# A change to a kernel

A Trainium2 kernel in raw Bass. Each change is traced through the code before it is run; then its result is given, and at the end why.

## The inputs

The reference program's inputs, by name, type and shape:

~~~text
x: float32 [8, 256, 128]
ctx_512: float32 [8, 1601, 64]
L0_xattn_Wk: float32 [128, 128]
L0_xattn_bk: float32 [128]
L0_xattn_Wq: float32 [128, 128]
L0_xattn_bq: float32 [128]
L0_xattn_Wv: float32 [128, 128]
L0_xattn_bv: float32 [128]
L0_xattn_Wck: float32 [64, 128]
L0_xattn_bck: float32 [128]
L0_xattn_Wcq: float32 [128, 128]
L0_xattn_bcq: float32 [128]
L0_xattn_Wcv: float32 [64, 128]
L0_xattn_bcv: float32 [128]
L0_xattn_Wp: float32 [128, 128]
L0_xattn_bp: float32 [128]
L0_ffn_kernel: float32 [128, 128]
L0_ffn_bias: float32 [128]
L0_ffn_a: float32 [128, 16]
L0_ffn_b: float32 [16, 128]
L1_xattn_ln1_g: float32 [128]
L1_xattn_ln1_b: float32 [128]
L1_xattn_ln2_g: float32 [128]
L1_xattn_ln2_b: float32 [128]
L1_xattn_a1_wq: float32 [16, 128, 32]
L1_xattn_a1_wk: float32 [16, 128, 32]
L1_xattn_a1_wv: float32 [16, 128, 32]
L1_xattn_a1_li1_w: float32 [512, 128]
L1_xattn_a1_li1_b: float32 [128]
L1_xattn_a1_lnx_g: float32 [128]
L1_xattn_a1_lnx_b: float32 [128]
L1_xattn_a1_lny_g: float32 [128]
L1_xattn_a1_lny_b: float32 [128]
L1_xattn_a1_ln3_g: float32 [128]
L1_xattn_a1_ln3_b: float32 [128]
L1_xattn_a1_li2_w: float32 [128, 512]
L1_xattn_a1_li2_b: float32 [512]
L1_xattn_a1_li3_w: float32 [512, 128]
L1_xattn_a1_li3_b: float32 [128]
L1_xattn_a2_wq: float32 [16, 128, 32]
L1_xattn_a2_wk: float32 [16, 64, 32]
L1_xattn_a2_wv: float32 [16, 64, 32]
L1_xattn_a2_li1_w: float32 [512, 128]
L1_xattn_a2_li1_b: float32 [128]
L1_xattn_a2_lnx_g: float32 [128]
L1_xattn_a2_lnx_b: float32 [128]
L1_xattn_a2_lny_g: float32 [64]
L1_xattn_a2_lny_b: float32 [64]
L1_xattn_a2_ln3_g: float32 [128]
L1_xattn_a2_ln3_b: float32 [128]
L1_xattn_a2_li2_w: float32 [128, 512]
L1_xattn_a2_li2_b: float32 [512]
L1_xattn_a2_li3_w: float32 [512, 128]
L1_xattn_a2_li3_b: float32 [128]
L1_ffn_W1: float32 [512, 128]
L1_ffn_b1: float32 [512]
L1_ffn_W2: float32 [128, 512]
L1_ffn_b2: float32 [128]
L2_xattn_Wq: float32 [128, 128]
L2_xattn_bq: float32 [128]
L2_xattn_Wk: float32 [64, 128]
L2_xattn_bk: float32 [128]
L2_xattn_Wv: float32 [64, 128]
L2_xattn_bv: float32 [128]
L2_ffn_w_shared_in: float32 [128, 256]
L2_ffn_w_shared_out: float32 [128, 128]
L2_ffn_w1_shared: float32 [128, 256]
L2_ffn_w2: float32 [8, 128, 128]
L2_ffn_w_gate: float32 [128, 8]
L2_ffn_gate_bias: float32 [8]
L3_xattn_Wq: float32 [128, 128]
L3_xattn_Wkv: float32 [256, 64]
L3_xattn_Wo: float32 [128, 128]
L3_ffn_w_gate: float32 [352, 128]
L3_ffn_w_up: float32 [352, 128]
L3_ffn_w_down: float32 [128, 352]
~~~

## The kernel

This version passes the check below. Parts that the changes do not touch are left out, as marked.

~~~python
from contextlib import ExitStack
import numpy as np
import concourse.bass as bass
from concourse import mybir
F32 = mybir.dt.float32
BF16 = mybir.dt.bfloat16
ALU = mybir.AluOpType
ACT = mybir.ActivationFunctionType
AX_X = mybir.AxisListType.X
RMAX = bass.bass_isa.ReduceOp.max
RADD = bass.bass_isa.ReduceOp.add
P = 128
B = 8
S = 256
QT = S // P
NT = B * QT
TOK = B * S
C = 128
CC = 64
LC = 1601
KT = -(-LC // P)
LCP = KT * P
H = 16
EPS = 1e-5
MASKED = -1e30
BANK = 512
# ... lines 27 to 30 left out
        self.ctx = ctx
# ... lines 32 to 34 left out
        self.ps = ctx.enter_context(nc.psum_tensor("ps", [P, 8, BANK], F32))
        self.ident = sb("ident", [P, P])
        self.identb = sb("identb", [P, P], BF16)
        self.ones = sb("ones_row", [1, P])
# ... lines 39 to 46 left out
def sems(nc, ctx, *names, start=0):
    made = [ctx.enter_context(nc.semaphore(n)) for n in names]
    if start:
        for s in made:
            nc.gpsimd.sem_inc(s, start)
    def clear_all():
        nums = sorted(s.num for s in made)
        while nums:
            n = 1
            while n < len(nums) and nums[n] == nums[0] + n:
                n += 1
            nc.gpsimd.sem_clear(range(nums[0], nums[0] + n))
            nums = nums[n:]
    ctx.callback(clear_all)
    return made
# ... lines 62 to 81 left out
        zeroed, done = sems(nc, ctx, "zeroed", "consts_done")
# ... lines 83 to 93 left out
def normalize(nc, k, src, dst, turns=()):
    n, c = NT, C
    with ExitStack() as ctx:
        stats_done, aggr_done, var_ready, rstd_ready, normed, turned, taken = sems(
            nc, ctx, "stats_done", "aggr_done", "var_ready", "rstd_ready", "normed", "turned", "taken")
# ... lines 99 to 134 left out
def transpose(nc, k, src, c, dsts):
    with ExitStack() as ctx:
        turned, taken = sems(nc, ctx, "turned", "taken")
        block = ctx.enter_context(nc.Block())
        @block.tensor
        def _(pe):
            for q in range(NT // 4):
                for i in range(4):
                    ins = pe.transpose(k.ps[0:c, q, P * i:P * i + P], src(4 * q + i), k.ident[:])
                ins.then_inc(turned, 1)
        @block.scalar
        def _(act):
            for q in range(NT // 4):
                act.wait_ge(turned, q + 1)
                for dst, g, b in dsts:
                    out = dst[0:c, BANK * q:BANK * q + BANK]
                    if g is None:
                        act.activation(out, k.ps[0:c, q, :], ACT.Copy).then_inc(taken, 1)
                    else:
                        act.activation(out, k.ps[0:c, q, :], ACT.Identity, scale=g, bias=b).then_inc(taken, 1)
def linear_tokens(nc, k, n, terms, bias, out, add=None):
    per = max(1, BANK // n) if n == C else 1
# ... lines 157 to 207 left out
        spread, copied, scaled, done = sems(nc, ctx, "spread", "copied", "scaled", "affine_done")
# ... lines 209 to 225 left out
        (done,) = sems(nc, ctx, "add_done")
# ... lines 227 to 236 left out
    plan = [("project", 0)]
# ... lines 238 to 261 left out
    use = {s: n for n, s in enumerate(ring_steps)}
    per = len(ring_steps)
# ... lines 264 to 271 left out
        pr = sb("probs", [P, 2 * hb, keys])
        pm = None if causal else sb("probs_masked", [P, 2 * hb, 3 * P])
        ot = sb("ot", [P, S])
# ... lines 275 to 278 left out
        cleared, set_up, masks, batch_in, v_full, v_free, ring_full, free0, free1 = sems(
            nc, ctx, "cleared", "set_up", "masks", "batch_in", "v_full", "v_free", "ring_full", "ring_free0",
            "ring_free1",
            start=START)
# ... lines 283 to 286 left out
        ring_free = [free0, free1]
        def ring(step):
            return k.ps[:, use[step] % 2, :]
        def wait_ring_reuse(pe, b, step):
            u = use[step]
            pe.wait_ge(ring_free[u % 2], START + b * (per // 2) + u // 2)
        def wait_consumed(eng, b, step):
            u = use[step]
            eng.wait_ge(ring_free[u % 2], START + b * (per // 2) + u // 2 + 1)
        def wait_ring(pe, b, step, *consumed):
            wait_ring_reuse(pe, b, step)
            for other in consumed:
                if use[other] % 2 != use[step] % 2:
                    wait_consumed(pe, b, other)
        def wait_produced(eng, b, step):
            eng.wait_ge(ring_full, START + b * per + use[step] + 1)
# ... lines 303 to 489 left out
R = CC + 1
CH = -(-LC // 4)
CHUNKS = [(CH * c, min(CH * c + CH, LC)) for c in range(4)]
GROUPS = [range(4 * c, min(4 * c + 4, KT)) for c in range(4)]
SLOT = 64
PAIRS = 6
def cross_attention(nc, k, split, nh, d, scale, ctx_t, q_in, wq, wk, wv, y, ctx_tokens=None):
# ... lines 497 to 510 left out
        tiles = range(t0, min(t0 + tg, KT))
# ... lines 512 to 523 left out
    turns = lambda g: [("q_turn", g)] + ([("k_turn", g, 0), ("k_turn", g, 1)] if split else [])
# ... lines 525 to 542 left out
        wide = (0.55 * gps + 1.6) / bps
# ... lines 544 to 553 left out
        return sorted(out, key=lambda e: e[0])
# ... lines 555 to 570 left out
    ringed = ("keys", "queries", "q_turn", "k_turn", "maxima", "max_turn")
    by_batch = sorted(schedule(), key=lambda e: -e[1])
    ring_steps = [s for _, _, s in by_batch if s[0] in ringed]
    use = {s: n for n, s in enumerate(ring_steps)}
    per = len(ring_steps)
# ... lines 576 to 581 left out
    with ExitStack() as ctx:
# ... lines 583 to 586 left out
        pr = sb("probs", [P, 2, 4 * S])
        ot = sb("ot", [P, ow])
# ... lines 589 to 594 left out
            kf = sb("kf", [P, KT, C])
            ktok = sb("ktok", [P, KT, H * SLOT], BF16)
            kparts = ktok[:].rearrange("p t (h s) -> p (t h) s", s=SLOT)
            kt = sb("kt", [P, nb, LC], BF16)
# ... lines 599 to 608 left out
        a_in, b_in, cleared, set_up, q_in_place, parts, ring_full, free0, free1 = sems(
            nc, ctx, "ctx_a_in", "ctx_b_in", "cleared", "set_up", "q_in_place", "parts", "ring_full",
            "ring_free0", "ring_free1",
            start=START)
# ... lines 613 to 616 left out
        ring_free = [free0, free1]
        def ring(step, dt=F32):
            bank = k.ps[:, use[step] % 2, :]
            return bank if dt == F32 else bank.bitcast(dt)
        def wait_ring_reuse(pe, b, step):
            u = use[step]
            pe.wait_ge(ring_free[u % 2], START + b * (per // 2) + u // 2)
        def wait_consumed(eng, b, step):
            u = use[step]
            eng.wait_ge(ring_free[u % 2], START + b * (per // 2) + u // 2 + 1)
# ... lines 627 to 630 left out
        def wait_produced(eng, b, step):
            eng.wait_ge(ring_full, START + b * per + use[step] + 1)
# ... lines 633 to 864 left out
        def _(act):
            def emit(i0, steps):
                for off, step in steps:
# ... lines 868 to 907 left out
                    elif kind == "scores":
# ... lines 909 to 913 left out
                        _, tiles, squares = group(g)
                        n = S * len(squares)
                        m = min(P, LC - P * tiles[-1])
                        act.activation(pr[0:m, g % 2, 0:n], pair(u)[0:m, 0:n], ACT.Exp,
                                       scale=scale).then_inc(s_free, 1)
# ... lines 919 to 921 left out
        def _(dve):
            def emit(i0, steps):
                for off, step in steps:
                    kind, g = step[0], step[1]
                    b = i0 + off
                    if kind == "split" and split:
                        kv = kf[:].rearrange("p t (h c) -> p (t h) c", c=8)
# ... lines 929 to 934 left out
                        if g in (1, 2, 5):
                            dst, src = ((24, 32), k1) if g == 1 else ((40, 48), k1) if g == 2 else ((32, 40), k2)
# ... lines 937 to 945 left out
                    elif kind == "split":
# ... lines 947 to 959 left out
                        else:
                            dve.wait_ge(parts, START + nsplit * b + 4)
                            dve.tensor_tensor(yhl[CC:P, 0:LC], ctx_a[0:CC, 0:LC], yhl[0:CC, 0:LC],
                                              ALU.subtract).then_inc(parts, 1)
                        if common and g == 4:
                            dve.tensor_copy(cmn[:], qtok[:, :, 0, CC]).then_inc(q_half, 1)
                    elif split and kind in ("q_turn", "max_turn"):
                        wait_produced(dve, b, step)
                        q = q1 if kind == "q_turn" else q2
                        for j, done in ((0, q_half), (1, ring_free[use[step] % 2])):
                            rows = slice(SLOT * j, SLOT * j + SLOT)
                            dve.tensor_copy(q[rows, g, j, :], ring(step, BF16)[rows, 0:S]).then_inc(done, 1)
                    elif kind == "maxima":
# ... lines 973 to 978 left out
                        dve.tensor_reduce(mx[:, g % 2, i, n % 4:n % 4 + 1], ring(step)[:, 0:hi - lo], AX_X,
                                          ALU.max).then_inc(ring_free[use[step] % 2], 1)
# ... lines 981 to 985 left out
                    elif kind == "weigh" and apart:
                        a, tiles, _ = group(g)
                        m = min(P, LC - P * tiles[-1])
                        dve.wait_ge(s_free, START + nsu * b + nv + g + 1)
# ... lines 990 to 995 left out
                    elif kind == "take":
                        if apart:
                            dve.wait_ge(summed, START + no * b + g + 1)
                        else:
                            dve.wait_ge(pv_done, START + ns * b + gps * (g + 1))
                        dve.wait_ge(y_full, START + no * b + g)
                        dve.tensor_copy(ot[:], obank).then_inc(o_free, 1)
                    elif kind == "turn":
                        dve.wait_ge(y_full, START + no * b + g + 1)
                        yb = ybank[:, 0:S].rearrange("p (q j n) -> p q j n", q=QT, j=og)
                        if apart:
                            sums = ybank[:, S:2 * S].rearrange("p (q j n) -> p q j n", q=QT, j=og)[:, :, :, 0]
                        else:
                            sums = yb[:, :, :, d]
                        dve.reciprocal(rden[:], sums).then_inc(rden_ready, 1)
                        dve.wait_ge(rden_ready, START + no * b + g + 1)
                        for qt in range(QT):
                            o = y[:, bass.ds(QT * b + qt, 1), d * og * g:d * og * (g + 1)]
                            dve.tensor_tensor(
                                o.rearrange("p t (j n) -> p (t j) n", n=d), yb[:, qt, :, 0:d],
                                rden[:, qt, :].rearrange("p (j n) -> p j n", n=1).broadcast_to([P, og, d]),
                                ALU.mult).then_inc(y_half if qt == 0 else y_free, 1)
# ... lines 1018 to 1022 left out
CH = -(-LC // 4)
CHUNKS = [(CH * c, min(CH * c + CH, LC)) for c in range(4)]
PIECES = 6
KPIECE = (0, 1, 0, 1, 2, 0)
QPIECE = (0, 0, 1, 1, 0, 2)
PROWS = 8 * PIECES
SROWS = PROWS + 2
# ... lines 1030 to 1089 stand in the diff
        ctx_s = sb("ctx_s", [P, 2, LC])
        kf = sb("kf", [P, LC])
        kp = [sb(f"k{i}", [P, LC], BF16) for i in range(3)]
        kt = sb("kt", [P, 2, GH, LC], BF16)
        qf = y.rearrange("p t c -> p (t c)")
        qp = [sb(f"q{i}", [P, TOK], BF16) for i in range(3)]
        qs = sb("qs", [P, GH, TOK], BF16)
        v = sb("v_cur", [P, 2, KT, H * 9])
        pr = sb("probs", [P, 3, 4 * S])
        ot = sb("ot", [P, S])
        rden = sb("rden", [P, QT, 4])
# ... lines 1101 to 1167 stand in the diff
                                     sg[4 * j:4 * j + 4, n % 2, :]).then_inc(neg_in[n % 2], 16)
        @block.tensor
# ... lines 1170 to 1233 stand in the diff
                    b, a = n // GT, n % GT
# ... lines 1235 to 1245 stand in the diff
                        ins = pe.matmul(obank[32 * jj:32 * jj + 9, :], v[0:m, b % 2, t, 9 * h:9 * h + 9],
                                        pr[0:m, u % 3, at:at + S], start=(t == 0), stop=(t == KT - 1))
                    ins.then_inc(pv_done, 1)
                elif kind == "turn":
                    n = step[1]
# ... lines 1251 to 1339 stand in the diff
                    wait_consumed(dve, *maxes[n])
                    wait(dve, cut, 2 * (n - 1))
# ... lines 1342 to 1352 stand in the diff
                    dve.reciprocal(rden[:], yb[:, :, :, 8]).then_inc(rden_ready, 1)
                    dve.wait_ge(rden_ready, n + 1)
                    for qt in range(QT):
# ... lines 1356 to 1387 stand in the diff
                    pool.wait_ge(cut, 2 * n + 1)
                    pool.tensor_tensor(out[:, :, :, 1, :], neg, out[:, :, :, 0, :], ALU.subtract).then_inc(cut, 1)
def vec_row(ap):
    return ap.rearrange("(a n) -> a n", a=1)
def vec_col(ap):
    return ap.rearrange("(n a) -> n a", a=1)
def clear(nc, *tiles):
    with ExitStack() as ctx:
        (cleared,) = sems(nc, ctx, "cleared")
        block = ctx.enter_context(nc.Block())
        @block.gpsimd
        def _(pool):
            for t, value in tiles:
                pool.memset(t, value).then_inc(cleared, 1)
def quantize_weight(nc, k, w, add, factor, floor, lo, hi, rescale):
    rounder = 1.5 * 2.0 ** 23
    with ExitStack() as ctx:
        m, ma, s, r = (k.sb(n, [P, 1], F32, ctx) for n in ("qm", "qma", "qs", "qr"))
        dve_step, reduced = sems(nc, ctx, "dve_step", "reduced")
        block = ctx.enter_context(nc.Block())
        @block.vector
        def _(dve):
# ... lines 1410 to 1412 left out
            dve.tensor_scalar(s[:], ma[:], factor, floor, ALU.mult, ALU.add).then_inc(dve_step, 1)
# ... lines 1414 to 1416 left out
            dve.tensor_scalar(w, w, r[:], rounder, ALU.mult, ALU.add).then_inc(dve_step, 1)
            dve.wait_ge(dve_step, 4)
            dve.tensor_scalar(w, w, rounder, hi, ALU.subtract, ALU.min).then_inc(dve_step, 1)
            dve.wait_ge(dve_step, 5)
            if rescale:
                dve.tensor_scalar(w, w, lo, s[:], ALU.max, ALU.mult).then_inc(dve_step, 1)
            else:
                dve.tensor_scalar(w, w, lo, None, ALU.max).then_inc(dve_step, 1)
# ... lines 1425 to 1428 left out
def quantize_fp4(nc, k, x, n):
    with ExitStack() as ctx:
# ... lines 1431 to 1433 left out
        dve_step, abs_ready, sign_ready = sems(nc, ctx, "dve_step", "abs_ready", "sign_ready")
# ... lines 1435 to 1437 left out
        def _(dve):
            def above(out, v, rest):
                return dve.scalar_tensor_tensor(out=out[:], in0=a[:], scalar=v, in1=rest[:], op0=ALU.is_gt, op1=ALU.add)
            steps = [
# ... lines 1442 to 1468 left out
def transpose_weight(nc, k, pieces):
    with ExitStack() as ctx:
        turned, taken = sems(nc, ctx, "turned", "taken")
# ... lines 1472 to 1486 left out
def gated(nc, k, n, lhs_a, lhs_b, rhs_a, rhs_b, out):
    count = len(out)
# ... lines 1489 to 1522 left out
        last = LC - LCP + P
# ... lines 1524 to 1595 left out
        folded, taken = sems(nc, ctx, "folded", "taken")
# ... lines 1597 to 1616 left out
        dve_step, exped = sems(nc, ctx, "dve_step", "exped")
        wide = lambda ap, n: ap.rearrange("p (t a) -> p t a", a=1).broadcast_to([P, NT, n])
# ... lines 1619 to 1683 left out
        xt, y, y2 = sb("xt", [P, TOK]), sb("y", [P, NT, C]), sb("y2", [P, NT, C])
# ... lines 1685 to 1704 left out
        at = sb("xa_t", [16, TOK])
# ... lines 1706 to 1732 left out
    scale = float(d ** -0.5)
# ... lines 1734 to 1736 left out
        xt, y, gb = sb("xt", [P, TOK]), sb("y", [P, NT, H * d]), sb("gb", [P, 2 * C])
        rows, cols = sb("ln_rows", [1, 4, C]), sb("ln_cols", [P, 6])
# ... lines 1739 to 1779 left out
        xt, ht = sb("xt", [P, TOK]), sb("ht", [P, 4, TOK])
# ... lines 1781 to 1791 left out
def layer2(nc, k, a, xn):
    with ExitStack() as c0:
        sb = lambda name, shape, dt=F32: k.sb(name, shape, dt, c0)
        xt, qt, yc = sb("xt", [P, TOK]), sb("qt", [P, TOK]), sb("yc", [P, NT, CC])
        wq, bq, wk, wv, bv = sb("wq", [P, C]), sb("bq", [P, 1]), sb("wk", [P, R]), sb("wv", [CC, C]), sb("bv", [1, C])
# ... lines 1797 to 1805 left out
        xt, st, ht = sb("xt", [P, TOK]), sb("shared_t", [P, TOK]), sb("hid_t", [P, TOK])
# ... lines 1807 to 1820 left out
def layer3(nc, k, a, xn):
    with ExitStack() as c0:
        sb = lambda name, shape, dt=F32: k.sb(name, shape, dt, c0)
        xt, y = sb("xt", [P, TOK]), sb("y", [P, NT, C])
        wq, wk, wv, wo = sb("wq", [P, C]), sb("wk", [P, C]), sb("wv", [P, H * 9]), sb("wo", [P, C])
# ... lines 1826 to 1830 left out
    with ExitStack() as c0:
        sb = lambda name, shape, dt=F32: k.sb(name, shape, dt, c0)
        I = 352
        rows = [(0, P), (P, 2 * P), (2 * P, I)]
        xt, h = sb("xt", [P, TOK]), sb("h", [P, NT, I])
# ... lines 1836 to 1852 left out
        for j, (lo, hi) in enumerate(rows):
# ... lines 1854 to 1874 left out
def spaced(w, d, width, fill=0.0):
    w = np.asarray(w)
    w = w.reshape(w.shape[:-1] + (H, d))
    out = np.zeros(w.shape[:-1] + (width,), w.dtype)
    out[..., 0:d] = w
    if fill:
        out[..., d] = fill
    return out.reshape(w.shape[:-2] + (H * width,))
def columns(v):
    return np.asarray(v).reshape(-1, P).T
def with_row(w, row):
# ... lines 1886 to 1891 stand in the diff
    p = "L0_xattn_"
    a["l0_wq"], a["l0_wk"] = spaced(i[p + "Wq"], 8, 32), spaced(i[p + "Wk"], 8, 32)
    a["l0_bq"], a["l0_bk"] = columns(spaced(i[p + "bq"], 8, 32)), columns(spaced(i[p + "bk"], 8, 32, 1.0))
# ... lines 1895 to 1901 stand in the diff
    none = np.zeros(H * 32, np.float32)
    a["l1_wq"], a["l1_wk"] = spaced(heads("a1_wq"), 32, 64), spaced(heads("a1_wk"), 32, 64)
    a["l1_qb"], a["l1_kb"] = columns(spaced(none, 32, 64)), columns(spaced(none, 32, 64, 1.0))
    a["l1_wv"] = spaced(heads("a1_wv"), 32, 33)
    a["l1_wv2"] = with_row(heads("a2_wv"), none)
    a["l1_wq2_t"] = i[p + "a2_wq"].reshape(4, 4, C, 32).transpose(1, 3, 0, 2).reshape(P, 4, C)
    a["l1_wk2_t"] = i[p + "a2_wk"].reshape(4, 4, CC, 32).transpose(1, 3, 0, 2).reshape(P, 4, CC)
    for m in ("a1_", "a2_"):
        a[p + m + "li2_b_cols"] = columns(i[p + m + "li2_b"])
    a["l1_w1_t"], a["l1_w2_t"], a["l1_b1"] = i["L1_ffn_W1"].T, i["L1_ffn_W2"].T, columns(i["L1_ffn_b1"])
# ... lines 1912 to 1918 stand in the diff
    import concourse.bacc as bacc
    from concourse.bass_utils import run_bass_kernel_spmd
    nc = bacc.Bacc("TRN2", target_bir_lowering=False, num_devices=1)
# ... lines 1922 to 1927 left out
~~~

## The check

Each version is built for the chip and then run in the instruction-level simulator with its race detector on. The run must end, and the outputs must be finite and agree with the reference within bounds. A version can fail by a data race, a semaphore race, a deadlock, NaN or inf, wrong values, a read of memory that it has not written, or a refusal by the build. The simulator fills memory that was never written with NaN and refuses most reads of bytes that still belong to an earlier tile.

## Change 1, to the kernel above

~~~diff
--- before.py
+++ after.py
@@ -1030,60 +1030,70 @@
 GH = 8
 GT = 4
 NG = B * GT
-LEAD = 10
+PER = KT * GT
+LEAD = 8
 KT_IN = 16 * 2 * PIECES
 def split_plan():
-    per = KT * GT
-    out = [(-72.0, ("ctx", 0)), (-71.9, ("ctx", 1)), (-70.0, ("qproj", 0)), (-69.9, ("qtake", 0))]
-    for c in range(4):
-        if c:
-            out += [(-60.0 + c, ("qproj", c)), (-59.9 + c, ("qtake", c))]
-    out += [(-69.0, ("qsend", 0)), (-56.0, ("qsend", 1))]
+    slots = [(-80.0, ("qproj", 0))] + [(-70.0 + c, ("qproj", c)) for c in range(1, 4)]
+    steps = [(-90.0, ("ctx", 0)), (-90.0, ("ctx", 1)), (-89.0, ("ones",)), (-74.0, ("qsplit", 0)), (-73.9, ("qsend", 0)),
+             (-42.4, ("qsplit", 1)), (-42.3, ("qsend", 1))]
     for b in range(B):
-        at = per * (b - 1)
-        early = 0.0 if b else 1.0
+        at = PER * (b - 1)
         if b >= 2:
-            out.append((at - 24, ("ctx", b)))
-        for c in range(4):
-            out += [(at - 14 + 0.5 * c, ("kproj", b, c)), (at - 13.6 + 0.5 * c, ("ktake", b, c))]
-        out += [(at - 11, ("ksplit", b)), (at + 0.2 - 3 * early, ("ksend", b))]
-        for s in range(5):
-            out += [(at + 8 + 0.7 * s, ("vproj", b, s)), (at + 8.4 + 0.7 * s, ("vtake", b, s))]
-    chunks = []
+            steps.append((at - 34, ("ctx", b)))
+        slots += [(at - 22.5 + c, ("kproj", b, c)) for c in range(4)]
+        steps += [(at - 17 + 2.4 * i, ("ksplit", b, i)) for i in range(4)]
+        for a in range(GT):
+            send = at - 7 + 8 * a - (1.5 * a + 2 if b == 0 else 0)
+            steps += [(send + (0.65 if b else 0.1) * i, ("ksend", b, a, i)) for i in range(2 * PIECES)]
+        slots += [(at + 9.5 + s, ("vproj", b, s)) for s in range(5)]
     for n in range(NG):
-        at = KT * (n - 1) - LEAD
-        chunks += [(at + KT * (i + 0.5) / 32, ("max", n, i)) for i in range(32)]
-        end = at + KT
-        out += [(end + 0.1, ("place", n)), (end + 0.3, ("cut", n)), (end + 2.6, ("neg", n)),
-                (end + 3.0, ("negtake", n)), (end + 3.5, ("negsend", n))]
-        last = KT * (n + 1)
-        out += [(last + 0.6, ("take", n)), (last + 1.3, ("turn", n)), (last + 1.8, ("finish", n))]
-    for u in range(NG * KT):
-        out += [(u - 0.9, ("scores", u)), (u, ("exp", u)), (u + 0.95, ("weigh", u))]
-    ringed = {"qproj", "kproj", "vproj", "neg", "turn"}
-    out = sorted(out + chunks, key=lambda e: e[0])
-    plan, use, skip = [], {}, False
-    count = 0
-    for i, (_, step) in enumerate(out):
+        lo = KT * (n - 1) - LEAD
+        hi = lo + KT
+        steps += [(lo + KT * (i + 0.5) / 32, ("max", n, i)) for i in range(32)]
+        steps += [(hi, ("place", n)), (hi + 0.1, ("cut", n)), (hi + 4.6, ("negsend", n))]
+        slots.append((hi + 4.5, ("neg", n)))
+    slots = sorted(slots + [(u, ("scores", u)) for u in range(NG * KT)], key=lambda e: e[0])
+    steps.sort(key=lambda e: e[0])
+    plan, turns = [], []
+    for i, (_, step) in enumerate(slots):
+        until = slots[i + 1][0] - 1 if i + 1 < len(slots) else 1e9
+        plan.append(("fill",) + step)
+        plan += turns
+        turns = []
+        while steps and steps[0][0] < until:
+            plan.append(steps.pop(0)[1])
+        if i >= 2 and slots[i - 2][1][0] == "scores":
+            u = slots[i - 2][1][1]
+            plan.append(("weigh", u))
+            if u % KT == KT - 1:
+                turns = [("turn", u // KT)]
+        if i:
+            plan.append(("drain",) + slots[i - 1][1])
+        if turns:
+            plan.append(("take", turns[0][1]))
+    last = NG * KT - 1
+    plan += [("weigh", last - 1), ("drain", "scores", last), ("weigh", last), ("take", NG - 1), ("turn", NG - 1)]
+    slot = {step: i for i, (_, step) in enumerate(slots)}
+    out, ring, skip = [], {}, False
+    for step in plan:
         if step[0] == "max":
             if skip:
                 skip = False
                 continue
-            wide = count % 2 == 0 and step[2] < 31
+            wide = len(ring) % 2 == 0 and step[2] < 31
             step = step + (2 if wide else 1,)
             skip = wide
-        if step[0] == "max" or step[0] in ringed:
-            use[step] = count
-            count += 1
-        plan.append(step)
-    return plan, use
+        if step[0] in ("max", "turn"):
+            ring[step] = len(ring)
+        out.append(step)
+    return out, slot, ring
 def split_cross(nc, k, scale, ctx_t, xt, wq, bq, wk, wv, y):
-    plan, use = split_plan()
+    plan, slot, ring = split_plan()
     maxes = {}
     for s in plan:
         if s[0] == "max":
             maxes.setdefault(s[1], []).append(s)
-    per = KT * GT
     with ExitStack() as ctx:
         def sb(name, shape, dt=F32):
             return k.sb(name, shape, dt, ctx)
@@ -1101,67 +1111,70 @@
         mx, negm = sb("mx", [P, 2, 32]), sb("negm", [P, 2, 8])
         pc = sb("max_pieces", [P, 2, QT, 8], BF16)
         sg = sb("max_rows", [8, 2, S], BF16)
-        ring_full, free_pair, free_one, s_full, exped, pv_done, taken, turned, rden_ready, y_half, placed, cut = sems(
-            nc, ctx, "ring_full", "free_pair", "free_one", "s_full", "exped", "pv_done", "taken", "turned",
-            "rden_ready", "y_half", "placed", "cut")
-        ones_set, ones_in, o_clear, ctx_in0, ctx_in1, q_cut, q_in0, q_in1 = sems(
-            nc, ctx, "ones_set", "ones_in", "o_clear", "ctx_in0", "ctx_in1", "q_cut", "q_in0", "q_in1")
-        k_cut, kt_in0, kt_in1, neg_in0, neg_in1 = sems(
-            nc, ctx, "k_cut", "kt_in0", "kt_in1", "neg_in0", "neg_in1")
-        ring_free = (free_pair, free_one)
+        ring_full, free_pair, free_one, s_full, s_free, pv_done, taken, rden_ready, y_half, placed, cut = sems(
+            nc, ctx, "ring_full", "free_pair", "free_one", "s_full", "s_free", "pv_done", "taken", "rden_ready",
+            "y_half", "placed", "cut")
+        ones_set, ones_in, o_clear, ctx_in0, ctx_in1, q_cut0, q_cut1, q_in0, q_in1, k_cut, neg_in0, neg_in1 = sems(
+            nc, ctx, "ones_set", "ones_in", "o_clear", "ctx_in0", "ctx_in1", "q_cut0", "q_cut1", "q_in0", "q_in1",
+            "k_cut", "neg_in0", "neg_in1")
+        kt_in = [sems(nc, ctx, *[f"kt_in{u}_{a}" for a in range(GT)]) for u in range(2)]
+        ring_free, q_cut = (free_pair, free_one), (q_cut0, q_cut1)
         ctx_in, q_in, neg_in = (ctx_in0, ctx_in1), (q_in0, q_in1), (neg_in0, neg_in1)
-        kt_in = (kt_in0, kt_in1)
-        def ring(step, i=0):
-            return k.ps[:, 4 + i if use[step] % 2 == 0 else 6, :]
-        def freed(step):
-            return ring_free[use[step] % 2]
+        QPART = (slice(0, BANK), slice(BANK, TOK))
         def wait(eng, sem, count):
             if count > 0:
                 eng.wait_ge(sem, count)
+        def spair(step):
+            return k.ps[:, 2 * (slot[step] % 2):2 * (slot[step] % 2) + 2, :]
+        def wait_filled(eng, step):
+            eng.wait_ge(s_full, slot[step] + 1)
+        def wait_drained(eng, step):
+            eng.wait_ge(s_free, slot[step] + 1)
+        def bank(step, i=0):
+            return k.ps[:, 4 + i if ring[step] % 2 == 0 else 6, :]
+        def freed(step):
+            return ring_free[ring[step] % 2]
         def wait_ring_reuse(pe, step):
-            wait(pe, freed(step), use[step] // 2)
-        def wait_produced(eng, step):
-            eng.wait_ge(ring_full, use[step] + 1)
+            wait(pe, freed(step), ring[step] // 2)
+        def wait_ring(eng, step):
+            eng.wait_ge(ring_full, ring[step] + 1)
         def wait_consumed(eng, *steps):
             for f in range(2):
-                of = [use[s] for s in steps if use[s] % 2 == f]
+                of = [ring[s] for s in steps if ring[s] % 2 == f]
                 if of:
                     eng.wait_ge(ring_free[f], max(of) // 2 + 1)
-        def spair(u):
-            return k.ps[:, 2 * (u % 2):2 * (u % 2) + 2, :]
         def item(n, i):
             qt, gg, c, j = i // 16, i // 8 % 2, i // 2 % 4, i % 2
-            lo = min(CH * c, LC - CH)
-            return j, 2 * (n % GT) + gg, S * (n // GT) + P * qt, lo
+            return j, 2 * (n % GT) + gg, S * (n // GT) + P * qt, min(CH * c, LC - CH)
         obank = k.ps[:, 7, 0:S]
         block = ctx.enter_context(nc.Block())
         @block.sync
         def _(sp):
-            sp.wait_ge(ones_set, 2)
-            for j in range(2):
-                for u in range(2):
-                    sp.dma_start(kt[CC * j + PROWS:CC * j + SROWS, u, :, :], kp[2][0:2 * GH, :]).then_inc(ones_in, 16)
             for step in plan:
                 kind = step[0]
                 if kind == "ctx":
                     b = step[1]
                     if b >= 2:
-                        wait_produced(sp, ("vproj", b - 2, 4))
+                        wait_filled(sp, ("vproj", b - 2, 4))
                     sp.dma_start(ctx_s[0:CC, b % 2, :], ctx_t[b]).then_inc(ctx_in[b % 2], 16)
+                elif kind == "ones":
+                    sp.wait_ge(ones_set, 2)
+                    for j in range(2):
+                        for u in range(2):
+                            sp.dma_start(kt[CC * j + PROWS:CC * j + SROWS, u, :, :],
+                                         kp[2][0:2 * GH, :]).then_inc(ones_in, 16)
                 elif kind == "ksend":
-                    b = step[1]
-                    if b >= 2:
-                        sp.wait_ge(s_full, per * (b - 1))
-                    for piece, cuts in ((0, 1), (1, 3), (2, 4)):
-                        sp.wait_ge(k_cut, 4 * b + cuts)
-                        for p in range(PIECES):
-                            if KPIECE[p] == piece:
-                                for j in range(2):
-                                    sp.dma_start(kt[CC * j + 8 * p:CC * j + 8 * p + 8, b % 2, :, :],
-                                                 kp[piece][CC * j:CC * j + CC, :]).then_inc(kt_in[b % 2], 16)
+                    b, a, i = step[1], step[2], step[3]
+                    p, j = sorted(range(PIECES), key=lambda p: KPIECE[p])[i // 2], i % 2
+                    if b >= 2 and i == 0:
+                        wait_filled(sp, ("scores", PER * (b - 2) + KT * a + KT - 1))
+                    sp.wait_ge(k_cut, 4 * b + (1, 3, 4)[KPIECE[p]])
+                    rows = slice(CC * j + 16 * a, CC * j + 16 * a + 16)
+                    sp.dma_start(kt[CC * j + 8 * p:CC * j + 8 * p + 8, b % 2, 2 * a:2 * a + 2, :],
+                                 kp[KPIECE[p]][rows, :]).then_inc(kt_in[b % 2][a], 16)
                 elif kind == "negsend":
                     n = step[1]
-                    wait_consumed(sp, ("neg", n))
+                    wait_drained(sp, ("neg", n))
                     for j in range(2):
                         sp.dma_start(qs[CC * j + PROWS:CC * j + SROWS, 2 * (n % GT):2 * (n % GT) + 2,
                                         S * (n // GT):S * (n // GT) + S],
@@ -1170,64 +1183,63 @@
         def _(pe):
             for step in plan:
                 kind = step[0]
-                if kind == "qproj":
-                    c = step[1]
-                    wait_ring_reuse(pe, step)
-                    pe.matmul(ring(step), wq, xt[:, BANK * c:BANK * c + BANK], start=True,
-                              stop=True).then_inc(ring_full, 1)
-                elif kind == "kproj":
-                    b, c = step[1], step[2]
-                    lo, hi = CHUNKS[c]
-                    if b == 0 and c == 0:
-                        pe.wait_ge(ones_set, 1)
-                    pe.wait_ge(ctx_in[b % 2], 16 * (b // 2) + 16)
-                    wait_ring_reuse(pe, step)
-                    pe.matmul(ring(step)[:, 0:hi - lo], wk[0:R, :], ctx_s[0:R, b % 2, lo:hi], start=True,
-                              stop=True).then_inc(ring_full, 1)
-                elif kind == "vproj":
-                    b, s = step[1], step[2]
-                    wait_ring_reuse(pe, step)
-                    for i, t in enumerate(range(3 * s, min(3 * s + 3, KT))):
+                if kind == "fill":
+                    kind, of = step[1], step[1:]
+                    pair = spair(of)
+                    wait(pe, s_free, slot[of] - 1)
+                    if kind == "qproj":
+                        c = of[1]
+                        pe.matmul(pair[:, 0, :], wq, xt[:, BANK * c:BANK * c + BANK], start=True,
+                                  stop=True).then_inc(s_full, 1)
+                    elif kind == "kproj":
+                        b, c = of[1], of[2]
+                        lo, hi = CHUNKS[c]
+                        if b == 0 and c == 0:
+                            pe.wait_ge(ones_set, 1)
+                        pe.wait_ge(ctx_in[b % 2], 16 * (b // 2) + 16)
+                        pe.matmul(pair[:, 0, 0:hi - lo], wk[0:R, :], ctx_s[0:R, b % 2, lo:hi], start=True,
+                                  stop=True).then_inc(s_full, 1)
+                    elif kind == "vproj":
+                        b, s = of[1], of[2]
+                        for i, t in enumerate(range(3 * s, min(3 * s + 3, KT))):
+                            m = min(P, LC - P * t)
+                            ins = pe.matmul(pair[0:m, 0, H * 9 * i:H * 9 * i + H * 9],
+                                            ctx_s[0:R, b % 2, P * t:P * t + m], wv[0:R, :], start=True, stop=True)
+                        ins.then_inc(s_full, 1)
+                    elif kind == "neg":
+                        n = of[1]
+                        pe.wait_ge(cut, 2 * n + 2)
+                        for qt in range(QT):
+                            ins = pe.transpose(pair[:, 0, :].bitcast(BF16)[0:8, P * qt:P * qt + P],
+                                               pc[:, n % 2, qt, :], k.identb[:])
+                        ins.then_inc(s_full, 1)
+                    else:
+                        u = of[1]
+                        n, t = u // KT, u % KT
+                        b, a = n // GT, n % GT
                         m = min(P, LC - P * t)
-                        ins = pe.matmul(ring(step)[0:m, H * 9 * i:H * 9 * i + H * 9],
-                                        ctx_s[0:R, b % 2, P * t:P * t + m], wv[0:R, :], start=True, stop=True)
-                    ins.then_inc(ring_full, 1)
+                        if t == 0:
+                            pe.wait_ge(neg_in[n % 2], 32 * (n // 2) + 32)
+                        for jj in range(4):
+                            j, g = jj % 2, 2 * a + jj // 2
+                            rows = slice(CC * j, CC * j + SROWS)
+                            ins = pe.matmul(pair[0:m, j, S * (jj // 2):S * (jj // 2) + S],
+                                            kt[rows, b % 2, g, P * t:P * t + m], qs[rows, g, S * b:S * b + S],
+                                            start=True, stop=True)
+                        ins.then_inc(s_full, 1)
                 elif kind == "max":
                     n, i0, count = step[1], step[2], step[3]
                     b, a = n // GT, n % GT
                     if i0 == 0:
-                        pe.wait_ge(kt_in[b % 2], KT_IN * (b // 2) + KT_IN)
+                        pe.wait_ge(kt_in[b % 2][a], KT_IN * (b // 2) + KT_IN)
                         pe.wait_ge(q_in[0 if b < 2 else 1], 16 * 2 * PIECES)
                     wait_ring_reuse(pe, step)
                     for i in range(count):
                         j, g, tok, lo = item(n, i0 + i)
                         rows = slice(CC * j, CC * j + PROWS)
-                        ins = pe.matmul(ring(step, i)[:, 0:CH], qs[rows, g, tok:tok + P],
+                        ins = pe.matmul(bank(step, i)[:, 0:CH], qs[rows, g, tok:tok + P],
                                         kt[rows, b % 2, g, lo:lo + CH], start=True, stop=True)
                     ins.then_inc(ring_full, 1)
-                elif kind == "neg":
-                    n = step[1]
-                    pe.wait_ge(cut, 2 * n + 2)
-                    wait_ring_reuse(pe, step)
-                    for qt in range(QT):
-                        ins = pe.transpose(ring(step).bitcast(BF16)[0:8, P * qt:P * qt + P], pc[:, n % 2, qt, :],
-                                           k.identb[:])
-                    ins.then_inc(ring_full, 1)
-                elif kind == "scores":
-                    u = step[1]
-                    n, t = u // KT, u % KT
-                    b, a = n // GT, n % GT
-                    m = min(P, LC - P * t)
-                    if t == 0:
-                        pe.wait_ge(neg_in[n % 2], 32 * (n // 2) + 32)
-                    wait(pe, exped, u - 1)
-                    for jj in range(4):
-                        j, g = jj % 2, 2 * a + jj // 2
-                        rows = slice(CC * j, CC * j + SROWS)
-                        ins = pe.matmul(spair(u)[0:m, j, S * (jj // 2):S * (jj // 2) + S],
-                                        kt[rows, b % 2, g, P * t:P * t + m], qs[rows, g, S * b:S * b + S],
-                                        start=True, stop=True)
-                    ins.then_inc(s_full, 1)
                 elif kind == "weigh":
                     u = step[1]
                     n, t = u // KT, u % KT
@@ -1235,11 +1247,11 @@
                     m = min(P, LC - P * t)
                     if t == 0:
                         if a == 0:
-                            wait_consumed(pe, *[("vproj", b, s) for s in range(5)])
+                            wait_drained(pe, ("vproj", b, 4))
                         if n == 0:
                             pe.wait_ge(o_clear, 1)
                         wait(pe, taken, n)
-                    pe.wait_ge(exped, u + 1)
+                    wait_drained(pe, ("scores", u))
                     for jj in range(4):
                         j, h = jj % 2, 4 * a + jj
                         at = 2 * S * j + S * (jj // 2)
@@ -1251,89 +1263,108 @@
                     pe.wait_ge(taken, n + 1)
                     wait_ring_reuse(pe, step)
                     for i in range(QT):
-                        ins = pe.transpose(ring(step)[:, P * i:P * i + P], ot[:, P * i:P * i + P], k.ident[:])
+                        ins = pe.transpose(bank(step)[:, P * i:P * i + P], ot[:, P * i:P * i + P], k.ident[:])
                     ins.then_inc(ring_full, 1)
         @block.scalar
         def _(act):
             for step in plan:
                 kind = step[0]
-                if kind == "qtake":
-                    c = step[1]
-                    wait_produced(act, ("qproj", c))
-                    o = qf[:, BANK * c:BANK * c + BANK]
-                    if bq is None:
-                        act.activation(o, ring(("qproj", c)), ACT.Copy).then_inc(freed(("qproj", c)), 1)
+                if kind == "drain":
+                    kind, of = step[1], step[1:]
+                    pair = spair(of)
+                    if kind == "qproj":
+                        o = qf[:, BANK * of[1]:BANK * of[1] + BANK]
+                        wait_filled(act, of)
+                        if bq is None:
+                            act.activation(o, pair[:, 0, :], ACT.Copy).then_inc(s_free, 1)
+                        else:
+                            act.activation(o, pair[:, 0, :], ACT.Identity, bias=bq).then_inc(s_free, 1)
+                    elif kind == "kproj":
+                        b, c = of[1], of[2]
+                        lo, hi = CHUNKS[c]
+                        wait(act, k_cut, 4 * b)
+                        wait_filled(act, of)
+                        act.activation(kf[:, lo:hi], pair[:, 0, 0:hi - lo], ACT.Copy).then_inc(s_free, 1)
+                    elif kind == "vproj":
+                        b, s = of[1], of[2]
+                        tiles = range(3 * s, min(3 * s + 3, KT))
+                        n, m = len(tiles), min(P, LC - P * tiles[-1])
+                        wait(act, pv_done, PER * (b - 1))
+                        wait_filled(act, of)
+                        act.activation(v[0:m, b % 2, 3 * s:3 * s + n, :].rearrange("p t c -> p (t c)"),
+                                       pair[0:m, 0, 0:H * 9 * n], ACT.Copy).then_inc(s_free, 1)
+                    elif kind == "neg":
+                        n = of[1]
+                        wait(act, neg_in[n % 2], 32 * (n // 2))
+                        wait_filled(act, of)
+                        act.activation(sg[:, n % 2, :], pair[:, 0, :].bitcast(BF16)[0:8, 0:S],
+                                       ACT.Copy).then_inc(s_free, 1)
                     else:
-                        act.activation(o, ring(("qproj", c)), ACT.Identity, bias=bq).then_inc(freed(("qproj", c)), 1)
+                        u = of[1]
+                        m = min(P, LC - P * (u % KT))
+                        wait(act, pv_done, u - 2)
+                        wait_filled(act, of)
+                        act.activation(pr[0:m, u % 3, :], pair[0:m].rearrange("p a n -> p (a n)"), ACT.Exp,
+                                       scale=scale).then_inc(s_free, 1)
                 elif kind == "qsend":
                     part = step[1]
-                    toks = slice(0, BANK) if part == 0 else slice(BANK, TOK)
                     for piece, cuts in ((0, 1), (1, 3), (2, 4)):
-                        act.wait_ge(q_cut, 4 * part + cuts)
+                        act.wait_ge(q_cut[part], cuts)
                         for p in range(PIECES):
                             if QPIECE[p] == piece:
                                 for j in range(2):
-                                    act.dma_start(qs[CC * j + 8 * p:CC * j + 8 * p + 8, :, toks],
-                                                  qp[piece][CC * j:CC * j + CC, toks]).then_inc(q_in[part], 16)
-                elif kind == "ktake":
-                    b, c = step[1], step[2]
-                    of = ("kproj", b, c)
-                    lo, hi = CHUNKS[c]
-                    wait(act, k_cut, 4 * b)
-                    wait_produced(act, of)
-                    act.activation(kf[:, lo:hi], ring(of)[:, 0:hi - lo], ACT.Copy).then_inc(freed(of), 1)
-                elif kind == "vtake":
-                    b, s = step[1], step[2]
-                    of = ("vproj", b, s)
-                    tiles = range(3 * s, min(3 * s + 3, KT))
-                    n, m = len(tiles), min(P, LC - P * tiles[-1])
-                    wait(act, pv_done, per * (b - 1))
-                    wait_produced(act, of)
-                    act.activation(v[0:m, b % 2, 3 * s:3 * s + n, :].rearrange("p t c -> p (t c)"),
-                                   ring(of)[0:m, 0:H * 9 * n], ACT.Copy).then_inc(freed(of), 1)
-                elif kind == "negtake":
-                    n = step[1]
-                    wait(act, neg_in[n % 2], 32 * (n // 2))
-                    wait_produced(act, ("neg", n))
-                    act.activation(sg[:, n % 2, :], ring(("neg", n)).bitcast(BF16)[0:8, 0:S],
-                                   ACT.Copy).then_inc(freed(("neg", n)), 1)
-                elif kind == "exp":
-                    u = step[1]
-                    m = min(P, LC - P * (u % KT))
-                    wait(act, pv_done, u - 2)
-                    act.wait_ge(s_full, u + 1)
-                    act.activation(pr[0:m, u % 3, :], spair(u)[0:m].rearrange("p a n -> p (a n)"), ACT.Exp,
-                                   scale=scale).then_inc(exped, 1)
+                                    act.dma_start(qs[CC * j + 8 * p:CC * j + 8 * p + 8, :, QPART[part]],
+                                                  qp[piece][CC * j:CC * j + CC, QPART[part]]).then_inc(q_in[part], 16)
                 elif kind == "take":
                     n = step[1]
                     if n >= 1:
-                        wait_produced(act, ("turn", n - 1))
+                        wait_ring(act, ("turn", n - 1))
                     act.wait_ge(pv_done, KT * (n + 1))
                     act.activation(ot[:], obank, ACT.Copy).then_inc(taken, 1)
+        def split_queries(eng, part):
+            o, done = QPART[part], q_cut[part]
+            wait_drained(eng, ("qproj", 0 if part == 0 else 3))
+            eng.tensor_copy(qp[0][:, o], qf[:, o]).then_inc(done, 1)
+            eng.wait_ge(done, 1)
+            eng.tensor_tensor(qf[:, o], qf[:, o], qp[0][:, o], ALU.subtract).then_inc(done, 1)
+            eng.wait_ge(done, 2)
+            eng.tensor_copy(qp[1][:, o], qf[:, o]).then_inc(done, 1)
+            eng.wait_ge(done, 3)
+            eng.tensor_tensor(qp[2][:, o], qf[:, o], qp[1][:, o], ALU.subtract).then_inc(done, 1)
+        def split_keys(eng, b, i):
+            if i == 0:
+                wait_drained(eng, ("kproj", b, 3))
+                if b:
+                    for a in range(GT):
+                        eng.wait_ge(kt_in[(b - 1) % 2][a], KT_IN * ((b - 1) // 2) + KT_IN)
+                eng.tensor_copy(kp[0][:], kf[:]).then_inc(k_cut, 1)
+            else:
+                eng.wait_ge(k_cut, 4 * b + i)
+                if i == 1:
+                    eng.tensor_tensor(kf[:], kf[:], kp[0][:], ALU.subtract).then_inc(k_cut, 1)
+                elif i == 2:
+                    eng.tensor_copy(kp[1][:], kf[:]).then_inc(k_cut, 1)
+                else:
+                    if b == 0:
+                        eng.wait_ge(ones_in, 16 * 4)
+                    eng.tensor_tensor(kp[2][:], kf[:], kp[1][:], ALU.subtract).then_inc(k_cut, 1)
         @block.vector
         def _(dve):
             dve.memset(obank, 0.0).then_inc(o_clear, 1)
             for step in plan:
                 kind = step[0]
-                if kind == "qsend":
-                    part = step[1]
-                    toks = slice(0, BANK) if part == 0 else slice(BANK, TOK)
-                    wait_consumed(dve, *[("qproj", c) for c in ((0,) if part == 0 else (1, 2, 3))])
-                    dve.tensor_copy(qp[0][:, toks], qf[:, toks]).then_inc(q_cut, 1)
-                    dve.wait_ge(q_cut, 4 * part + 1)
-                    dve.tensor_tensor(qf[:, toks], qf[:, toks], qp[0][:, toks], ALU.subtract).then_inc(q_cut, 1)
-                    dve.wait_ge(q_cut, 4 * part + 2)
-                    dve.tensor_copy(qp[1][:, toks], qf[:, toks]).then_inc(q_cut, 1)
-                    dve.wait_ge(q_cut, 4 * part + 3)
-                    dve.tensor_tensor(qp[2][:, toks], qf[:, toks], qp[1][:, toks], ALU.subtract).then_inc(q_cut, 1)
+                if kind == "qsplit" and step[1] == 0:
+                    split_queries(dve, 0)
+                elif kind == "ksplit" and step[1] == 0:
+                    split_keys(dve, 0, step[2])
                 elif kind == "max":
                     n, i0, count = step[1], step[2], step[3]
                     wait(dve, placed, n - 1)
-                    wait_produced(dve, step)
+                    wait_ring(dve, step)
                     if count == 2:
                         src = k.ps[:, 4:6, 0:CH]
                     else:
-                        src = ring(step)[:, 0:CH].rearrange("p (a n) -> p a n", a=1)
+                        src = bank(step)[:, 0:CH].rearrange("p (a n) -> p a n", a=1)
                     dve.tensor_reduce(mx[:, n % 2, i0:i0 + count], src, AX_X, ALU.max).then_inc(freed(step), 1)
                 elif kind == "place":
                     n = step[1]
@@ -1342,11 +1373,11 @@
                     dve.tensor_reduce(negm[:, n % 2, :].rearrange("p (q j) -> p q j", j=2),
                                       mx[:, n % 2, :].rearrange("p (q c j) -> p q j c", c=4, j=2), AX_X, ALU.max,
                                       negate=True).then_inc(placed, 1)
-                elif kind == "finish":
+                elif kind == "turn":
                     n = step[1]
                     b, a = n // GT, n % GT
-                    wait_produced(dve, ("turn", n))
-                    yb = ring(("turn", n))[:, 0:S].rearrange("p (q j n) -> p q j n", q=QT, j=4)
+                    wait_ring(dve, step)
+                    yb = bank(step)[:, 0:S].rearrange("p (q j n) -> p q j n", q=QT, j=4)
                     if n >= 1:
                         dve.wait_ge(y_half, n)
                         wait_consumed(dve, ("turn", n - 1))
@@ -1356,32 +1387,22 @@
                         o = y[:, QT * b + qt, 32 * a:32 * a + 32].rearrange("p (j n) -> p j n", n=8)
                         r = rden[:, qt, :].rearrange("p (j n) -> p j n", n=1).broadcast_to([P, 4, 8])
                         dve.tensor_tensor(o, yb[:, qt, :, 0:8], r,
-                                          ALU.mult).then_inc(y_half if qt == 0 else freed(("turn", n)), 1)
+                                          ALU.mult).then_inc(y_half if qt == 0 else freed(step), 1)
         @block.gpsimd
         def _(pool):
             pool.memset(ctx_s[CC:R, :, :], 1.0).then_inc(ones_set, 1)
             pool.memset(kp[2][0:2 * GH, :], 1.0).then_inc(ones_set, 1)
             for step in plan:
                 kind = step[0]
-                if kind == "ksplit":
-                    b = step[1]
-                    wait_consumed(pool, *[("kproj", b, c) for c in range(4)])
-                    if b == 0:
-                        pool.wait_ge(ones_in, 16 * 4)
-                    else:
-                        pool.wait_ge(kt_in[(b - 1) % 2], KT_IN * ((b - 1) // 2) + KT_IN)
-                    pool.tensor_copy(kp[0][:], kf[:]).then_inc(k_cut, 1)
-                    pool.wait_ge(k_cut, 4 * b + 1)
-                    pool.tensor_tensor(kf[:], kf[:], kp[0][:], ALU.subtract).then_inc(k_cut, 1)
-                    pool.wait_ge(k_cut, 4 * b + 2)
-                    pool.tensor_copy(kp[1][:], kf[:]).then_inc(k_cut, 1)
-                    pool.wait_ge(k_cut, 4 * b + 3)
-                    pool.tensor_tensor(kp[2][:], kf[:], kp[1][:], ALU.subtract).then_inc(k_cut, 1)
+                if kind == "qsplit" and step[1] == 1:
+                    split_queries(pool, 1)
+                elif kind == "ksplit" and step[1] >= 1:
+                    split_keys(pool, step[1], step[2])
                 elif kind == "cut":
                     n = step[1]
                     pool.wait_ge(placed, n + 1)
                     if n >= 2:
-                        wait_produced(pool, ("neg", n - 2))
+                        wait_filled(pool, ("neg", n - 2))
                     neg = negm[:, n % 2, :].rearrange("p (q g j) -> p q j g", q=QT, g=2)
                     out = pc[:, n % 2, :, :].rearrange("p q (j e g) -> p q j e g", j=2, e=2)
                     pool.tensor_copy(out[:, :, :, 0, :], neg).then_inc(cut, 1)
@@ -1886,6 +1907,7 @@
     w = np.asarray(w)
     return np.concatenate([w, np.asarray(row)[None], np.zeros((P - 1 - w.shape[0], w.shape[1]), w.dtype)], 0)
 QORDER = [16 * g + 8 * j + e for j in range(2) for e in range(8) for g in range(8)]
+KORDER = [16 * (2 * f + g) + 8 * j + e for j in range(2) for f in range(4) for e in range(8) for g in range(2)]
 def laid_out(inputs):
     i = {n: np.asarray(v) for n, v in inputs.items()}
     a = {n: i[n] for n in NATURAL}
@@ -1895,7 +1917,7 @@
     a["l0_wv"], a["l0_bv"] = spaced(i[p + "Wv"], 8, 9), spaced(i[p + "bv"], 8, 9, 1.0)[None]
     a["ctx_t"] = i["ctx_512"].transpose(0, 2, 1)
     a["l0_wcq"], a["l0_bcq"] = i[p + "Wcq"][:, QORDER], i[p + "bcq"][QORDER][:, None]
-    a["l0_wck"] = with_row(i[p + "Wck"], i[p + "bck"])[:, QORDER]
+    a["l0_wck"] = with_row(i[p + "Wck"], i[p + "bck"])[:, KORDER]
     a["l0_wcv"] = with_row(spaced(i[p + "Wcv"], 8, 9), spaced(i[p + "bcv"], 8, 9, 1.0))
     p = "L1_xattn_"
     heads = lambda w: i[p + w].transpose(1, 0, 2).reshape(i[p + w].shape[1], -1)
@@ -1912,7 +1934,7 @@
     a["l2_wk_t"] = np.concatenate([i["L2_xattn_Wk"].T, i["L2_xattn_bk"][:, None]], 1)
     kv = i["L3_xattn_Wkv"].T
     a["l3_wq_t"], a["l3_wo_t"] = i["L3_xattn_Wq"].T[:, QORDER], i["L3_xattn_Wo"].T
-    a["l3_wk_t"] = with_row(kv[:, 0:C], np.zeros(C, np.float32))[:, QORDER]
+    a["l3_wk_t"] = with_row(kv[:, 0:C], np.zeros(C, np.float32))[:, KORDER]
     a["l3_wv_t"] = with_row(spaced(kv[:, C:], 8, 9), spaced(np.zeros(C, np.float32), 8, 9, 1.0))
     return {n: np.ascontiguousarray(v) for n, v in a.items()}
 def kernel(**inputs):
~~~

### Trace

1. The diff, in order.
   - `split_plan`: builds a list of PSUM `slots` (qproj, kproj, vproj, neg, scores) and a list of `steps`, merged into fill/drain/weigh/take/turn. `LEAD` goes from 10 to 8. The ring keeps only max and turn.
   - Semaphores: `exped` and `turned` go, `s_free` comes. `q_cut` splits in two. `kt_in` becomes one per parity and group.
   - Helpers: `spair` (banks 0-3) is indexed by slot, `bank` (4-6) by ring.
   - SP: `ones` becomes a step; `ksend` goes per group and piece.
   - PE and ACT: projections and neg move into `spair`; drains run on ACT.
   - DVE/Pool: `split_queries` part 0 and `split_keys` b=0 run on DVE, the rest on Pool. `finish` merges into `turn`.
   - Host: `KORDER` replaces `QORDER` for key weights.

2. Slot reuse. Fill of slot i runs `wait(pe, s_free, slot[of] - 1)`. Slots 0 and 1 do not wait. Slot 2 needs 1 (drain 0), slot i needs drains 0..i-2, which covers the previous user of pair i%2. PE alone increments `s_full`, ACT alone `s_free`, one per slot in slot order, so `slot+1` names the right event. Banks 0-3, 4-6 and 7 stay disjoint.

3. Does the plan weigh each u once? Iteration i emits weigh of slot i-2, then drain i-1. The last two slots are scores 414 and 415 (neg 31 sits at 399.5), matching the tail `weigh last-1, drain last, weigh last, take, turn`. Drain u waits `pv_done` u-2, so weigh u-3 has left `pr[u%3]`. Each count matches its index.

4. Take and turn. When u%13==12, take follows that iteration's drain and turn follows the next fill. PE's next group waits `taken, n`; take n waits for turn n-1 in the ring before overwriting `ot`. The final group takes the tail. PE and DVE walk the same plan, so ring numbers agree.

5. Ring widths. A wide max needs even `len(ring)` and index below 31; it uses banks 4 and 5 and skips the following max, which is the same n. An even turn uses bank 4, an odd one bank 6. Reuse waits for use//2 earlier frees of that parity. DVE frees in that order, the turn only at `qt == 1`.

6. Could the sparse prologue deadlock? Slot times are -80; -74.5..-71.5; -69..-67; -42.5..-38.5; -22.5..-19.5; -3.5; 0.
   - `qsend 0` (-73.9) needs the next slot above -72.9, so it comes after fill of kproj(0,1). ACT drained qproj 0 one iteration earlier, so its wait on DVE's `q_cut[0]` can be met.
   - `qsend 1` lands after fill vproj(0,1); drain of qproj 3 came after fill vproj(0,0).
   - `ksplit(1,0)` on Pool precedes, in the plan, the drain of kproj(1,3), which stands after fill neg 0. PE's neg 0 waits for `cut`, queued on Pool behind that split. Is this a ring? ACT's drain needs only `s_full` from kproj(1,3) and `k_cut` 4, not neg, so ACT goes ahead and Pool follows.
   - Scores 0 waits `neg_in`, whose send waits for the neg 0 drain. That drain needs neg's fill and nothing of scores 0.

7. Steady-state order, b=2. The last `ksend(1,3,11)` has time 24.15; `ksplit(2,0)` is at 35, after kproj(2,3) at 32.5. `ksend(2,3,0)` is at 69 and waits for scores 51. `max` of n=8 starts at 83, after `ksend(2,0,11)` at 52.15. For n, place is at 13n-8, cut at 13n-7.9, neg at 13n-3.5, scores at 13n. None of these waits points to work queued behind it.

8. `kt_in` counts. Each parity/group gets 2·6 DMAs × 16 = 192 = `KT_IN` per round. Waits are for the full round total, so partial engine increments cannot pass them. As the Trainium skill's DMA page warns, two DMAs sharing a semaphore can fill a count early. Can b+2 start before the waits for b? It needs `wait_filled` on the last scores of that group, beyond PE's wait, and a `k_cut` value Pool gives only after its own `kt_in` wait. It cannot.

9. `k_cut` has two incrementers. DVE makes 1..4; Pool's fifth follows `eng.wait_ge(kt_in[(b - 1) % 2][a], ...)` for all four groups, whose last sends waited for 4. ACT's wait for 4 in kproj(1,0..3) precedes `wait_drained(kproj(1,3))`. No wait is ambiguous. The same chain orders DVE's `kp` writes before Pool's.

10. Buffer reuse. `kp` is overwritten only after every send from it landed. `kf` drains wait `4*b`. `ksend` for b>=2 waits only at i==0, but later pieces are on the same SP stream. Scores of a group come after its maxes through `neg_in`, so filled scores imply finished max reads. `ctx_s` reloads after vproj(b-2,4); `v` drains wait `PER * (b - 1)`, all weighs through batch b-2. `pc`, `sg` and `negm` keep waits on neg n-2, `neg_in` and `cut`.

11. Ones rows. `kp[2]` is set to 1.0, sent after `ones_set` 2, and overwritten at i==3 after `ones_in` 64. The same wait orders rows 48-49 of `kt` before scores through `k_cut`, `ksend`, `kt_in` and max.

12. `y` doubles as `qf`. Turn of batch b>=2 writes columns from 512, which Pool's part-1 split reads. The chain is `q_cut[1]` 4, `qsend`, `q_in[1]`, PE max at b>=2, `ring_full`, DVE. Columns below 512 are handled on DVE after ACT's drain.

13. Layout. `KORDER` index is 64j+16f+2e+g, so rows 64j+16a..+16 are e outer, g inner, matching destination `[8 partitions e, 2 groups 2a..2a+1, LC]`. The list has 2·4·8·2=128 entries; column 16(2f+g)+8j+e equals `QORDER`'s at group 2f+g. Sorted pieces are 0,2,5,1,3,4 with thresholds 1,1,1,3,3,4.

14. Legality and bounds. Pool touches only SBUF in both splits. vproj fills 432 of 512 columns; chunks of 401 and 398 cover `kf`. Neg transposes bf16 to a bf16 view with an even, unit-step run. No SBUF tile grows.

15. The riskiest new access is the per-group key send into `kt` while other groups are read; `wait_filled(sp, ("scores", PER * (b - 2) + KT * a + KT - 1))` closes it. The second risk, the shared `k_cut`, is closed by the four `kt_in` waits. No fault was found; the forecast is a pass, with remaining doubt in the hand-traced plan.

Verdict before the run: it passes the check (chance of passing: 85 in 100).

### Result

The version passed the check. It also gave the right result on a Trainium2 chip.

## Why change 1 passed

A near version deadlocked:

~~~text
DeadlockException: Deadlock detected!
simulate(): machine quiescent with 16 timeline(s) still parked — deadlock:
  core 0 I-10195: parked on SemWait { wait: SyncWait { sync_type: semaphore, id: 141, ant_name: Some("s_free"), wait_mode: sem_ge_imm, wait_value: Some(1), wait_reg: None }, receive_overhead_ns: 7 }
  core 0 I-1107: parked on SemWait { wait: SyncWait { sync_type: semaphore, id: 157, ant_name: Some("k_cut"), wait_mode: sem_ge_imm, wait_value: Some(1), wait_reg: None }, receive_overhead_ns: 0 }
[cut]
~~~

From that version to this one:

~~~diff
--- before.py
+++ after.py
@@ -1036,6 +1036,6 @@
 def split_plan():
     slots = [(-80.0, ("qproj", 0))] + [(-70.0 + c, ("qproj", c)) for c in range(1, 4)]
-    steps = [(-90.0, ("ctx", 0)), (-90.0, ("ctx", 1)), (-89.0, ("ones",)), (-78.0, ("qsplit", 0)), (-77.0, ("qsend", 0)),
-             (-66.0, ("qsplit", 1)), (-64.0, ("qsend", 1))]
+    steps = [(-90.0, ("ctx", 0)), (-90.0, ("ctx", 1)), (-89.0, ("ones",)), (-74.0, ("qsplit", 0)), (-73.9, ("qsend", 0)),
+             (-42.4, ("qsplit", 1)), (-42.3, ("qsend", 1))]
     for b in range(B):
         at = PER * (b - 1)
~~~

The place most easily broken is the merge of `steps` into the slot order. ACT runs the plan in order and owns both the `drain` of the query projection and `qsend`. `qsend` waits for `q_cut`, which the split raises only after `wait_drained(eng, ("qproj", 0 if part == 0 else 3))`. A `qsend` placed ahead of that drain therefore blocks itself. This rule comes from the code.

The entries `(-74.0, ("qsplit", 0)), (-73.9, ("qsend", 0))` keep it right. Slots run qproj 0 at -80, kproj(0,0) at -74.5, kproj(0,1) at -73.5, kproj(0,2) at -72.5. Drain of qproj 0 is emitted with kproj(0,0); both steps fall below -73.5 and come one iteration later. Part 1 at -42.4 and -42.3 follows fill vproj(0,1), after drain qproj 3.

The near version had -78.0 and -77.0, below -75.5, so both came right after the first fill, before any drain. The message shows `s_free` awaited at 1, so the first drain never ran; it names no engine, and both DVE's split of part 0 and PE's fill of slot 2 (`wait(pe, s_free, slot[of] - 1)`) wait for that count. It also shows `k_cut` at 1, likely SP's first `ksend` behind it. ACT's own wait is not in the part shown. The old -64.0 also put `qsend 1` before drain qproj 3; that alone is not run. The version shown passed the simulator and, separately, gave the right result on a chip.

The trace in hindsight. Step 6 decided it: it placed both `qsend` steps after the drains that feed them, which is exactly what the near version lacked. Its slot times and bounds recount correctly.

Step 10 is false in "`ksend` for b>=2 waits only at i==0": the `wait_filled` on scores is limited to i==0, but `sp.wait_ge(k_cut, 4 * b + (1, 3, 4)[KPIECE[p]])` runs at every i. Its conclusion stands.

Step 7 generalised from sampled times; the run settles that doubt about the hand-traced plan, since no deadlock occurred.

To carry over. When steps are merged by time keys into one plan that in-order engines share, check that a step waiting on a drain's result is emitted after that drain on the engine that runs both.
